# A change to a kernel

A Trainium2 kernel in raw Bass. Each change is traced through the code before it is run; then its result is given, and at the end why.

## The inputs

From the reference program:

~~~python
kernel_name = 'mk_cond_resid_d1_seqx_r2_3a38c0'
_drawn_inputs = setup_inputs
def setup_inputs(seed: int=0):
    np.random.seed(seed)
    _w = jnp.asarray
    def _rec_inputs():
        import jax
        import jax.numpy as jnp
        _rk = jax.random.key(seed)
        x = -0.0003929 + 0.9999 * jax.random.normal(jax.random.fold_in(_rk, 1), (8, 1024, 512), jnp.float32)
        _lenS = 1024 - jax.random.randint(jax.random.fold_in(_rk, 7), (8,), 0, max(1, 1024 // 4) + 1, jnp.int32)
        _lenS2 = 1024 - jax.random.randint(jax.random.fold_in(_rk, 8), (8,), 0, max(1, 1024 // 4) + 1, jnp.int32)
        itok_BxS_2_50255 = jax.random.randint(jax.random.fold_in(_rk, 11), (8, 1024), 2, 25128, jnp.int32)
        cond_1024 = -0.00920427 + 1.00102 * jax.random.normal(jax.random.fold_in(_rk, 12), (8, 512), jnp.float32)
        return (x, itok_BxS_2_50255, cond_1024)
    x, itok_BxS_2_50255, cond_1024 = _rec_inputs()
    def _L0_cond_setup():
        import jax, jax.numpy as jnp
        import numpy as np
        HASH_PRIME = 5099
        MIN_CAPACITY = 4
        key = jax.random.key(seed)
        ks = jax.random.split(key, 8)
        B, T, D, F, E = (8, 1024, 512, 1024, 16)
        return {'x': jax.random.normal(ks[0], (B, T, D), dtype=jnp.float32), 'token_ids': jax.random.randint(ks[1], (B, T), 0, 50257, dtype=jnp.int32), 'shift_state': jax.random.normal(ks[2], (B, D), dtype=jnp.float32), 'time_maa_k': jax.random.uniform(ks[3], (D,), dtype=jnp.float32), 'time_maa_r': jax.random.uniform(ks[4], (D,), dtype=jnp.float32), 'w_recept': jax.random.normal(ks[5], (D, D), dtype=jnp.float32) * 0.02, 'w_key': jax.random.normal(ks[6], (E, D, F), dtype=jnp.float32) * 0.02, 'w_value': jax.random.normal(ks[7], (E, F, D), dtype=jnp.float32) * 0.02}
    _L0_cond_all = _L0_cond_setup()
    _L0_cond_in = {k: v for k, v in _L0_cond_all.items() if k in ('time_maa_k', 'time_maa_r', 'w_recept', 'w_key', 'w_value')}
    del _L0_cond_all
    return {'x': x, 'itok_BxS_2_50255': itok_BxS_2_50255, 'cond_1024': cond_1024, 'L0_cond_time_maa_k': _L0_cond_in['time_maa_k'], 'L0_cond_time_maa_r': _L0_cond_in['time_maa_r'], 'L0_cond_w_recept': _L0_cond_in['w_recept'], 'L0_cond_w_key': _L0_cond_in['w_key'], 'L0_cond_w_value': _L0_cond_in['w_value']}
def setup_inputs(seed=0):
    import zlib
    import numpy as np
    out = dict(_drawn_inputs(seed))
    spreads = {}
    factors = {'cond_1024': 8.0, 'L0_cond_time_maa_r': 8.0, 'L0_cond_w_recept': 6.101}
    for name, (base, spread) in spreads.items():
        noise = np.random.default_rng([zlib.crc32(name.encode()), seed]).standard_normal(out[name].shape)
        drawn = base * np.exp(spread * noise) if base else spread * noise
        out[name] = jnp.asarray(drawn.astype(out[name].dtype))
    for name, factor in factors.items():
        out[name] = (out[name] * factor).astype(out[name].dtype)
    return out
~~~

## The kernel

This version passes the check below. Parts that the changes do not touch are left out, as marked.

~~~python
import math
from contextlib import ExitStack
import concourse.bass as bass
from concourse import mybir
F32 = mybir.dt.float32
F32R = mybir.dt.float32r
BF16 = mybir.dt.bfloat16
I32 = mybir.dt.int32
ALU = mybir.AluOpType
ACT = mybir.ActivationFunctionType
AX_X = mybir.AxisListType.X
HASH_PRIME = 5099
P = 128
RAW_SLOTS = 3
H_SLOTS = 3
X_SLOTS = 3
BLOCK = 32
MIX_SLOTS = 5
JB = 2
def moe_token_shift(nc, x, pairs, xs_t, ids, maa_k, maa_r, w_recept_t, w_key, w_value, out, gates):
    B, T = ids.shape
    E, D, F = w_key.shape
    N = B * T
    C = N // E
    J = N // P
    ST = C // P
    A = N // P
    G = N // C
    Q = P // BLOCK
    DQ = D // Q
    SB = C // BLOCK
    GB = T // C
    JG = J // JB
    KD, KF = D // P, F // P
    assert E & (E - 1) == 0 and E * C == N and T & (T - 1) == 0 and T % J == 0 and T % C == 0
    assert D == 512 and F == 2 * D and ST == KD == Q == 4 and KF == 8 and G == 16
    assert DQ == KD * BLOCK
    unhash = pow(HASH_PRIME, -1, E)
    CHUNK = F
    FPC = CHUNK // D
    NCH = KD + KF // FPC
    N_CONST = 8
    PE_COUNT, PE_DROP, PE_INVERT, PE_SPREAD = 12, 22, 41, 44
    DVE_ROUTE = (6, 8, 14, 16, 18, 19, 24, 25, 26, 28, 29, 30, 32, 33, 34, 36, 37, 42, 45)
    HALF = C // 2
    WARM = 8
    BANKS = 7
    SIG_AFTER = [(KD + 1, KD + 2, KD + 3, KD + 3)] + [
        tuple(g * KD + a for a in (KD + 2, KD + 2, KD + 3, KD + 3)) for g in range(1, G)]
    FIRST_XK = (60, 61, 62, 63)
    FIRST_KEY = (46, 49, 52, 55)
    TAIL = ((0, D // 2), (D // 2, D))
    with ExitStack() as ctx:
        def sb(name, shape, dt):
            return ctx.enter_context(nc.sbuf_tensor(name, shape, dt))
        def psum(name):
            return ctx.enter_context(nc.psum_tensor(name, [P, 512], F32))
        def sem(name):
            return ctx.enter_context(nc.semaphore(name))
        ident = sb("ident", [P, P], F32)
        maar = sb("maar", [P, KD], F32)
        keep_r = sb("keep_r", [P, KD], F32)
        maak = sb("maak", [P, KD], F32)
        sigmoid_table = sb("sigmoid_table", [P, 1], F32)
        mask = sb("mask", [P, A], F32)
        row_tok = sb("row_tok", [P, A], I32)
        row_pair = sb("row_pair", [P, E * SB], I32)
        raw = sb("raw", [P, RAW_SLOTS, CHUNK], F32)
        gate = sb("gate", [P, ST, D], F32)
        phase1_words = []
        with ExitStack() as phase1:
            def p1(name, shape, dt=F32):
                phase1_words.append(math.prod(shape[1:]))
                return phase1.enter_context(nc.sbuf_tensor(name, shape, dt))
            xT = p1("xT", [P, X_SLOTS, KD, 1 + C])
            wr_raw = p1("wr_raw", [P, KD, D])
            wr_hi = p1("wr_hi", [P, KD, D], F32R)
            wr_lo = p1("wr_lo", [P, KD, D], F32R)
            mix = p1("mix", [P, MIX_SLOTS, C])
            xr_hi = p1("xr_hi", [P, 2, KD, C], F32R)
            xr_lo = p1("xr_lo", [P, 2, KD, C], F32R)
        pair_odd = sb("pair_odd", [P, SB, 2 * DQ], F32)
        wv_hi = sb("wv_hi", [P, KF, D], F32R)
        wv_lo = sb("wv_lo", [P, KF, D], F32R)
        hid = sb("hid", [P, H_SLOTS, C], F32)
        h_hi = sb("h_hi", [P, KF, C], F32R)
        h_lo = sb("h_lo", [P, KF, C], F32R)
        sb("phase1_rest", [P, sum(phase1_words) - 4 * KF * C - H_SLOTS * C - SB * 2 * DQ], F32)
        with ExitStack() as routing:
            def rt(name, shape, dt=F32):
                return routing.enter_context(nc.sbuf_tensor(name, shape, dt))
            residue = rt("residue", [P, E], I32)
            residue_b = rt("residue_b", [P, E], BF16)
            segment = rt("segment", [P, E, J], BF16)
            onehot = rt("onehot", [P, E, J], BF16)
            cum = rt("cum", [P, E, J])
            prod = rt("prod", [P, E, J])
            tri = rt("tri", [P, P], BF16)
            ones = rt("ones", [P, P], BF16)
            totals = rt("totals", [P, E], BF16)
            drop_total = rt("drop_total", [P, 1], BF16)
            index_b = rt("index_b", [P, P, JB], BF16)
            index_j = rt("index_j", [P, J], BF16)
            oh_b = rt("oh_b", [P, JG, P, JB], BF16)
            oh_a = rt("oh_a", [P, JG, A, JB], BF16)
            oh_aw = rt("oh_aw", [P, JG, 2, A, JB], BF16)
            b_b = rt("b_b", [P, J], BF16)
            a_b = rt("a_b", [P, J], BF16)
            wide = {name: rt(name, [P, J], dt) for name, dt in (
                ("id_i", I32), ("id_low", I32), ("id_low_b", BF16), ("e_i", I32), ("e_f", F32),
                ("slot_keep", F32), ("within", F32), ("keep", F32), ("drop", F32), ("drop_cum", F32),
                ("drop_rank", F32), ("slot_drop", F32), ("slot_diff", F32), ("slot_i", I32),
                ("b_i", I32), ("a_i", I32), ("ones_j", F32))}
            slot_base = rt("slot_base", [P, E])
            off = rt("off", [P, E])
            filled = rt("filled", [P, E])
            empty = rt("empty", [P, E])
            empty_incl = rt("empty_incl", [P, E])
            empty_excl = rt("empty_excl", [P, E])
            lane = rt("lane", [P, 1])
            slot_pos = rt("slot_pos", [P, ST])
            select = rt("select", [P, Q, Q, BLOCK])
            lane_i = rt("lane_i", [P, 1], I32)
            quarter_i = rt("quarter_i", [P, 1], I32)
            quarter = rt("quarter", [P, 1])
            tok_j = rt("tok_j", [P, A])
            tok_f = rt("tok_f", [P, A])
            zeros = rt("zeros", [P, P + C], BF16)
        id_i = wide["id_i"][:, :]
        wk_hi = sb("wk_hi", [P, KD, F], F32R)
        wk_lo = sb("wk_lo", [P, KD, F], F32R)
        xrow = sb("xrow", [P, ST, D], F32)
        pair_even = sb("pair_even", [P, SB, 2 * DQ], F32)
        prev_t = sb("prev_t", [P, 2, C], F32)
        cur_t = sb("cur_t", [P, 2, C], F32)
        xk_hi = sb("xk_hi", [P, KD, C], F32R)
        xk_lo = sb("xk_lo", [P, KD, C], F32R)
        pair = [pair_even, pair_odd]
        group_gate = [gate, wr_raw]
        acc = [psum(f"acc{i}") for i in range(BANKS)]
        rt_bank = psum("rt_bank")
        count_ps = rt_bank[:, 0:2 * E]
        drop_ps = rt_bank[:, 2 * E:2 * E + 1]
        inv_ps = rt_bank[:, P:P + 2 * A]
        tok_ps = rt_bank[:, 2 * P:2 * P + Q * A]
        def receptance_bank(g, t):
            return acc[(g * ST + t) % BANKS]
        def up_bank(e, m):
            return acc[(G * ST + e * (KF + ST) + m) % BANKS]
        def down_bank(e, t):
            return up_bank(e, KF + t)
        s_ids = sem("s_ids")
        s_maak = sem("s_maak")
        s_wrec = [sem(f"s_wrec{k}") for k in range(KD)]
        s_mix_left = sem("s_mix_left")
        s_maar = sem("s_maar")
        s_x_left = sem("s_x_left")
        s_zeros = sem("s_zeros")
        s_keep = sem("s_keep")
        s_left = sem("s_left")
        s_hi_left = sem("s_hi_left")
        s_lo_left = sem("s_lo_left")
        s_term = sem("s_term")
        s_raw = [sem(f"s_raw{i}") for i in range(RAW_SLOTS)]
        s_x = [[sem(f"s_x{b}{k}") for k in range(KD)] for b in range(X_SLOTS)]
        s_store = [[sem(f"s_store{b}{t}") for t in range(ST)] for b in range(2)]
        s_cur = [sem(f"s_cur{t}") for t in range(ST)]
        s_pair = [sem(f"s_pair{b}") for b in range(2)]
        s_gat = [sem(f"s_gat{t}") for t in range(ST)]
        s_scat = [sem(f"s_scat{t}") for t in range(ST)]
        s_zero = sem("s_zero")
        s_ident = sem("s_ident")
        s_table = sem("s_table")
        s_const = sem("s_const")
        s_index = sem("s_index")
        s_route = sem("s_route")
        s_totals = sem("s_totals")
        s_drops = sem("s_drops")
        s_count = sem("s_count")
        s_oh = sem("s_oh")
        s_inv = sem("s_inv")
        s_tok = sem("s_tok")
        s_spread = sem("s_spread")
        s_rows = sem("s_rows")
# ... lines 185 to 210 left out
            def load_group(g, k):
                if g >= X_SLOTS:
                    sp.wait_ge(s_mix, KD * (g - X_SLOTS) + k + 1)
                first = g * C + g // GB
                rows = slice(k * P, (k + 1) * P)
                if g == 0 and k == 0:
                    sp.dma_start(xT[:, 0, 0, 1 + HALF:1 + C], xs_t[rows, 1 + HALF:1 + C]).then_inc(
                        s_x[0][0], 16)
                else:
                    sp.dma_start(xT[:, g % X_SLOTS, k, :],
                                 xs_t[rows, first:first + 1 + C]).then_inc(s_x[g % X_SLOTS][k], 16)
            def store_gates(g):
                for t in range(ST):
                    sp.wait_ge(s_sig, g * ST + t + 1)
                    sp.dma_start(gates[g * C + t * P:g * C + (t + 1) * P, :],
                                 group_gate[g % 2][:, t, :]).then_inc(s_store[g % 2][t], 16)
            key = w_key.rearrange("e (k p) f -> e k p f", p=P)
            value = w_value.rearrange("e (c i p) d -> e c p i d", p=P, i=FPC)
            def load_weight(n):
                e, c = divmod(n, NCH)
                if n >= RAW_SLOTS:
                    sp.wait_ge(s_wlo, n - RAW_SLOTS + 1)
                slot = raw[:, n % RAW_SLOTS, :]
                if c < KD:
                    sp.dma_start(slot, key[e, c]).then_inc(s_raw[n % RAW_SLOTS], 16)
                else:
                    sp.dma_start(slot.rearrange("p (i d) -> p i d", i=FPC),
                                 value[e, c - KD]).then_inc(s_raw[n % RAW_SLOTS], 16)
            def load_w_recept(k):
                sp.dma_start(wr_raw[:, k, :], w_recept_t[k * P:(k + 1) * P, :]).then_inc(s_wrec[k], 16)
# ... lines 241 to 257 left out
                    for k in range(KD):
                        load_group(g + X_SLOTS, k)
                for c in range(KD):
                    if FIRST_KEY[c] // KD == g:
                        load_weight(RAW_SLOTS + c)
                store_gates(g)
            for n in range(RAW_SLOTS + KD, E * NCH):
                load_weight(n)
            for t in range(ST - 1):
                sp.wait_ge(s_scat[t], 16 * E)
            sp.wait_ge(s_scat[ST - 1], 16 * (E - 1 + len(TAIL)))
        @block.gpsimd
        def _(pool):
            small_ints = {"allow_small_or_imprecise_dtypes": True}
            pool.memset(ident[:, :], 0.0).then_inc(s_zero, 1)
            pool.wait_ge(s_zero, 1)
            pool.affine_select(out=ident[:, :], in_=ident[:, :], compare_op=ALU.not_equal, fill=1.0,
                               base=0, pattern=[[-1, P]], channel_multiplier=1).then_inc(s_ident, 1)
            pool.iota(residue[:, :], [[unhash, E]], base=0, channel_multiplier=0).then_inc(s_table, 1)
            pool.wait_ge(s_maar, 16)
            pool.tensor_scalar(keep_r[:, :], maar[:, :], -1.0, 1.0, ALU.mult, ALU.add).then_inc(s_keep, 1)
            pool.wait_ge(s_mix_left, 1)
            pool.tensor_copy(xr_hi[:, 0, 0, 0:HALF], mix[:, 0, 0:HALF]).then_inc(s_hi_left, 1)
            pool.wait_ge(s_mix, 1)
            pool.tensor_copy(xr_hi[:, 0, 0, HALF:C], mix[:, 0, HALF:C]).then_inc(s_hi_right, 1)
            pool.memset(segment[:, :, :], 1.0).then_inc(s_zero, 1)
            pool.wait_ge(s_zero, 2)
            pool.memset(segment[:, :, 0:1], 0.0).then_inc(s_table, 1)
            pool.memset(tri[:, :], 1.0).then_inc(s_zero, 1)
            pool.memset(ones[:, :], 1.0).then_inc(s_const, 1)
            pool.wait_ge(s_zero, 3)
            pool.affine_select(out=tri[:, :], in_=tri[:, :], compare_op=ALU.is_gt, fill=0.0,
                               base=0, pattern=[[1, P]], channel_multiplier=-1).then_inc(s_const, 1)
            pool.iota(slot_base[:, :], [[C, E]], base=-1, channel_multiplier=0,
                      **small_ints).then_inc(s_const, 1)
            pool.memset(wide["ones_j"][:, :], 1.0).then_inc(s_const, 1)
            pool.iota(lane[:, :], [[0, 1]], base=0, channel_multiplier=1,
                      **small_ints).then_inc(s_const, 1)
            pool.iota(lane_i[:, :], [[0, 1]], base=0, channel_multiplier=1).then_inc(s_const, 1)
            pool.iota(slot_pos[:, :], [[P, ST]], base=0, channel_multiplier=1,
                      **small_ints).then_inc(s_const, 1)
            pool.iota(index_j[:, :], [[1, J]], base=0, channel_multiplier=0,
                      **small_ints).then_inc(s_const, 1)
            pool.iota(index_b[:, :, :], [[1, P], [0, JB]], base=0, channel_multiplier=0,
                      **small_ints).then_inc(s_index, 1)
            def gather(table, e, t, rows, dst, s):
                a = e * ST + t
                pool.indirect_dma_start(dst, None, table,
                                        bass.IndirectOffsetOnAxis(rows[:, a:a + 1], 0)).then_inc(s, 16)
            def gather_cur(e, t):
                if e > 0:
                    pool.wait_ge(s_scat[t], 16 * e)
                gather(x, e, t, row_tok, xrow[:, t, :], s_cur[t])
            def gather_gate(e, t):
                if e > 0:
                    pool.wait_ge(s_res, (e - 1) * ST + t + 1)
                gather(gates, e, t, row_tok, gate[:, t, :], s_gat[t])
            def gather_pairs(e):
                if e >= 2:
                    pool.wait_ge(s_block, 2 * KD * (e - 1))
                for i in range(SB):
                    a = e * SB + i
                    pool.indirect_dma_start(pair[e % 2][:, i, :], None, pairs,
                                            bass.IndirectOffsetOnAxis(row_pair[:, a:a + 1], 0)).then_inc(
                                                s_pair[e % 2], 16)
            def scatter(e, t):
                a = e * ST + t
                pool.wait_ge(s_res, e * ST + t + 1)
                pool.indirect_dma_start(out, bass.IndirectOffsetOnAxis(row_tok[:, a:a + 1], 0),
                                        xrow[:, t, :], None).then_inc(s_scat[t], 16)
            def scatter_tail(part):
                lo, hi = TAIL[part]
                t = ST - 1
                a = E * ST - 1
                pool.wait_ge(s_res, E * ST + part)
                pool.indirect_dma_start(out, bass.IndirectOffsetOnAxis(row_tok[:, a:a + 1], 0),
                                        xrow[:, t, lo:hi], None,
                                        element_offset=lo).then_inc(s_scat[t], 16)
            pool.wait_ge(s_rows, 1)
# ... lines 337 to 363 left out
        def weight_dst(n, key, value):
            c = n % NCH
            return key[:, c, :] if c < KD else value[:, (c - KD) * FPC:(c - KD + 1) * FPC, :].rearrange(
                "p i d -> p (i d)")
        @block.scalar
        def _(act):
            def term(n):
                g, k = divmod(n, KD)
                first = HALF if n == 0 else 0
                act.wait_ge(s_x[g % X_SLOTS][k], 16 * (g // X_SLOTS + 1))
                if n == 0:
                    act.wait_ge(s_keep, 1)
                if n >= MIX_SLOTS:
                    act.wait_ge(s_rlo, n - MIX_SLOTS + 1)
                act.activation(mix[:, n % MIX_SLOTS, first:C], xT[:, g % X_SLOTS, k, 1 + first:1 + C],
                               ACT.Copy, scale=keep_r[:, k:k + 1]).then_inc(s_term, 1)
            def split_xr(n):
                g, k = divmod(n, KD)
                act.wait_ge(s_mix, n + 1)
                if g >= 2:
                    act.wait_ge(s_R, ST * (g - 1))
                act.copy(xr_hi[:, g % 2, k, :], mix[:, n % MIX_SLOTS, :]).then_inc(s_rhi, 1)
            def sigmoid(g, t):
                act.wait_ge(s_R, g * ST + t + 1)
                if g == 1 and t == 0:
                    act.wait_ge(s_wrlo, KD)
                if g > 1:
                    act.wait_ge(s_store[g % 2][t], 16 * (g // 2))
                act.activation(group_gate[g % 2][:, t, :], receptance_bank(g, t)[:, :], ACT.Sigmoid).then_inc(s_sig, 1)
# ... lines 393 to 405 left out
            def split_xk(e, k):
                act.wait_ge(s_xk, e * KD + k + 1)
                if e > 0:
                    act.wait_ge(s_U, KF * e)
                act.copy(xk_hi[:, k, :], prev_t[:, k % 2, :]).then_inc(s_xhi, 1)
            def relu(n):
                act.wait_ge(s_U, n + 1)
                if n >= H_SLOTS:
                    act.wait_ge(s_hlo, n - H_SLOTS + 1)
                act.activation(hid[:, n % H_SLOTS, :], up_bank(*divmod(n, KF))[:, :], ACT.Relu).then_inc(s_relu, 1)
            def split_hidden(n):
                act.wait_ge(s_sq, n + 1)
                act.copy(h_hi[:, n % KF, :], hid[:, n % H_SLOTS, :]).then_inc(s_hhi, 1)
            def split_w_recept(k):
                act.wait_ge(s_wrec[k], 16)
                act.copy(wr_hi[:, k, :], wr_raw[:, k, :]).then_inc(s_wrhi, 1)
# ... lines 422 to 463 left out
        def _(dve):
            steps = [0]
            v = {name: t[:, :] for name, t in wide.items()}
            def step(ins, read_next=True):
                steps[0] += 1
                ins.then_inc(s_route, 1)
                if read_next:
                    dve.wait_ge(s_route, steps[0])
            def over_j(w):
                return w[:, :].unsqueeze(2).to_broadcast([P, w.shape[1], J])
            def over(w, n):
                return w.unsqueeze(1).to_broadcast([P, n, w.shape[1]])
            def by_group(w, n):
                return w.rearrange("p (g i) -> p g i", i=JB).unsqueeze(2).to_broadcast(
                    [P, w.shape[1] // JB, n, JB])
            def each_group(w, n):
                return w.unsqueeze(1).to_broadcast([P, n, w.shape[1], JB])
            def by_slots(w):
                return w[:, :, :].rearrange("p e j -> p j e")
            def routing():
                dve.wait_ge(s_table, 1)
                step(dve.tensor_scalar(residue[:, :], residue[:, :], E - 1, None, ALU.bitwise_and))
                step(dve.tensor_copy(residue_b[:, :], residue[:, :]), False)
                dve.wait_ge(s_ids, 16)
                step(dve.tensor_scalar(v["id_low"], v["id_i"], E - 1, None, ALU.bitwise_and))
                step(dve.tensor_copy(v["id_low_b"], v["id_low"]))
                step(dve.tensor_tensor(onehot[:, :, :], over(v["id_low_b"], E), over_j(residue_b),
                                       ALU.is_equal))
                yield
                dve.wait_ge(s_table, 2)
                dve.wait_ge(s_const, N_CONST)
                step(dve.tensor_tensor_scan(cum[:, :, :].rearrange("p e j -> p (e j)"),
                                            segment[:, :, :].rearrange("p e j -> p (e j)"),
                                            onehot[:, :, :].rearrange("p e j -> p (e j)"), 0.0,
                                            ALU.mult, ALU.add))
                dve.tensor_copy(totals[:, :], cum[:, :, J - 1]).then_inc(s_totals, 1)
                step(dve.tensor_scalar(v["e_i"], v["id_low"], HASH_PRIME % E, None, ALU.mult))
                step(dve.tensor_scalar(v["e_i"], v["e_i"], E - 1, None, ALU.bitwise_and))
                step(dve.tensor_copy(v["e_f"], v["e_i"]), False)
                yield
                dve.wait_ge(s_count, 1)
                step(dve.tensor_tensor(off[:, :], count_ps[:, 0:E], slot_base[:, :], ALU.add), False)
                step(dve.tensor_scalar(filled[:, :], count_ps[:, E:2 * E], float(C), None, ALU.min))
                step(dve.tensor_tensor(cum[:, :, :], cum[:, :, :], over_j(off), ALU.add), False)
                step(dve.tensor_scalar(empty[:, :], filled[:, :], -1.0, float(C), ALU.mult, ALU.add))
                yield
                step(dve.tensor_tensor(prod[:, :, :], cum[:, :, :], onehot[:, :, :], ALU.mult), False)
                step(dve.tensor_tensor_scan(empty_incl[:, :], v["ones_j"][:, 0:E], empty[:, :], 0.0,
                                            ALU.mult, ALU.add))
                yield
                step(dve.tensor_reduce(v["slot_keep"], by_slots(prod), AX_X, ALU.add), False)
                step(dve.tensor_tensor(empty_excl[:, :], empty_incl[:, :], empty[:, :], ALU.subtract))
                yield
                step(dve.scalar_tensor_tensor(v["within"], v["e_f"], -float(C), v["slot_keep"],
                                              ALU.mult, ALU.add))
                step(dve.tensor_scalar(v["drop"], v["within"], float(C), None, ALU.is_ge))
                step(dve.tensor_tensor_scan(v["drop_cum"], v["ones_j"], v["drop"], 0.0, ALU.mult,
                                            ALU.add))
                dve.tensor_copy(drop_total[:, :], v["drop_cum"][:, J - 1:J]).then_inc(s_drops, 1)
                step(dve.tensor_scalar(v["keep"], v["within"], float(C), None, ALU.is_lt), False)
                yield
                dve.wait_ge(s_count, 2)
                step(dve.tensor_scalar(v["drop_rank"], v["drop_cum"], drop_ps[:, 0:1], -1.0,
                                       ALU.add, ALU.add))
                step(dve.tensor_tensor(prod[:, :, :], over(v["drop_rank"], E), over_j(empty_excl),
                                       ALU.is_ge))
                yield
                step(dve.tensor_tensor(prod[:, :, :], prod[:, :, :], over_j(filled), ALU.mult))
                yield
                step(dve.tensor_reduce(v["slot_drop"], by_slots(prod), AX_X, ALU.add))
                yield
                step(dve.tensor_tensor(v["slot_drop"], v["slot_drop"], v["drop_rank"], ALU.add))
                step(dve.tensor_tensor(v["slot_diff"], v["slot_keep"], v["slot_drop"], ALU.subtract))
                step(dve.tensor_tensor(v["slot_diff"], v["slot_diff"], v["keep"], ALU.mult))
                step(dve.tensor_tensor(v["slot_i"], v["slot_diff"], v["slot_drop"], ALU.add))
                step(dve.tensor_scalar(v["a_i"], v["slot_i"], P.bit_length() - 1, None,
                                       ALU.logical_shift_right), False)
                step(dve.tensor_scalar(v["b_i"], v["slot_i"], P - 1, None, ALU.bitwise_and))
                step(dve.tensor_copy(a_b[:, :], v["a_i"]), False)
                step(dve.tensor_copy(b_b[:, :], v["b_i"]))
                yield
                dve.wait_ge(s_index, 1)
                for q in range(4):
                    js = slice(q * J // 4, (q + 1) * J // 4)
                    gs = slice(q * JG // 4, (q + 1) * JG // 4)
                    step(dve.tensor_tensor(oh_b[:, gs, :, :], by_group(b_b[:, js], P),
                                           each_group(index_b[:, :, :], JG // 4), ALU.is_equal), q == 3)
                    yield
                step(dve.tensor_tensor(oh_a[:, :, :, :], by_group(a_b[:, :], A),
                                       each_group(index_b[:, 0:A, :], JG), ALU.is_equal))
                yield
                step(dve.tensor_scalar(oh_aw[:, :, 0, :, :], oh_a[:, :, :, :], lane[:, 0:1], None,
                                       ALU.mult), False)
                yield
                dve.tensor_tensor(oh_aw[:, :, 1, :, :], oh_a[:, :, :, :], by_group(index_j[:, :], A),
                                  ALU.mult).then_inc(s_oh, 1)
                step(dve.tensor_tensor(mask[:, :].rearrange("p (e t) -> p e t", t=ST),
                                       slot_pos[:, :].unsqueeze(1).to_broadcast([P, E, ST]),
                                       filled[:, :].unsqueeze(2).to_broadcast([P, E, ST]), ALU.is_lt),
                     False)
                yield
                dve.wait_ge(s_ident, 1)
                step(dve.tensor_copy(select[:, :, :, :],
                                     ident[:, :].rearrange("p (b r) -> p b r", b=Q).unsqueeze(2)
                                     .to_broadcast([P, Q, Q, BLOCK])), False)
                dve.wait_ge(s_inv, 1)
                step(dve.tensor_copy(tok_j[:, :], inv_ps[:, A:2 * A]))
                dve.scalar_tensor_tensor(tok_f[:, :], inv_ps[:, 0:A], float(J), tok_j[:, :],
                                         ALU.mult, ALU.add).then_inc(s_tok, 1)
                dve.wait_ge(s_tok, 1)
                step(dve.tensor_copy(row_tok[:, :], tok_f[:, :]))
                step(dve.tensor_scalar(quarter_i[:, :], lane_i[:, :], BLOCK.bit_length() - 1, None,
                                       ALU.logical_shift_right))
                step(dve.tensor_copy(quarter[:, :], quarter_i[:, :]))
                yield
                dve.wait_ge(s_spread, 1)
                dve.tensor_scalar(row_pair[:, :].rearrange("p (a b) -> p b a", b=Q),
                                  tok_ps[:, :].rearrange("p (b a) -> p b a", b=Q), float(Q),
                                  quarter[:, 0:1], ALU.mult, ALU.add).then_inc(s_rows, 1)
                yield
            def mix_left():
                slot = mix[:, 0, 0:HALF]
                before, here = xT[:, 0, 0, 0:HALF], xT[:, 0, 0, 1:1 + HALF]
                factor = maar[:, 0:1]
                dve.wait_ge(s_x_left, 16)
                dve.tensor_tensor(slot, before, here, ALU.subtract).then_inc(s_left, 1)
                dve.wait_ge(s_left, 1)
                dve.wait_ge(s_maar, 16)
                dve.scalar_tensor_tensor(slot, slot, factor, here, ALU.mult, ALU.add).then_inc(s_mix_left, 1)
            def split_left():
                dve.wait_ge(s_hi_left, 1)
                dve.tensor_tensor(xr_lo[:, 0, 0, 0:HALF], mix[:, 0, 0:HALF],
                                  xr_hi[:, 0, 0, 0:HALF].bitcast(F32), ALU.subtract).then_inc(s_lo_left, 1)
            def mix_xr(n):
                g, k = divmod(n, KD)
                first = HALF if n == 0 else 0
                slot = mix[:, n % MIX_SLOTS, first:C]
                dve.wait_ge(s_term, n + 1)
                dve.scalar_tensor_tensor(slot, xT[:, g % X_SLOTS, k, first:C], maar[:, k:k + 1],
                                         slot, ALU.mult, ALU.add).then_inc(s_mix, 1)
            def split_xr(n):
                g, k = divmod(n, KD)
                first = HALF if n == 0 else 0
                if n == 0:
                    dve.wait_ge(s_hi_right, 1)
                else:
                    dve.wait_ge(s_rhi, n)
                dve.tensor_tensor(xr_lo[:, g % 2, k, first:C], mix[:, n % MIX_SLOTS, first:C],
                                  xr_hi[:, g % 2, k, first:C].bitcast(F32),
                                  ALU.subtract).then_inc(s_rlo, 1)
            def split_weight(n):
                dve.wait_ge(s_whi, n + 1)
                dve.tensor_tensor(weight_dst(n, wk_lo, wv_lo), raw[:, n % RAW_SLOTS, :],
                                  weight_dst(n, wk_hi, wv_hi).bitcast(F32), ALU.subtract).then_inc(s_wlo, 1)
            def mix_xk(e, c):
# ... lines 619 to 624 left out
                for half, dst in enumerate((prev, cur)):
                    first = half * DQ + c * BLOCK
                    dve.transpose(dst.rearrange("p (s r) -> p s r", r=BLOCK),
                                  pair[e % 2][:, :, first:first + BLOCK]).then_inc(s_block, 1)
                dve.wait_ge(s_block, 2 * n + 2)
                dve.tensor_tensor(prev, prev, cur, ALU.subtract).then_inc(s_xdiff, 1)
                dve.wait_ge(s_xdiff, n + 1)
                dve.scalar_tensor_tensor(prev, prev, maak[:, c:c + 1], cur,
                                         ALU.mult, ALU.add).then_inc(s_xk, 1)
            def split_xk(e, k):
                dve.wait_ge(s_xhi, e * KD + k + 1)
                dve.tensor_tensor(xk_lo[:, k, :], prev_t[:, k % 2, :], xk_hi[:, k, :].bitcast(F32),
                                  ALU.subtract).then_inc(s_xlo, 1)
            def square(n):
                dve.wait_ge(s_relu, n + 1)
                h = hid[:, n % H_SLOTS, :]
                dve.tensor_tensor(h, h, h, ALU.mult).then_inc(s_sq, 1)
            def split_hidden(n):
                dve.wait_ge(s_hhi, n + 1)
                dve.tensor_tensor(h_lo[:, n % KF, :], hid[:, n % H_SLOTS, :],
                                  h_hi[:, n % KF, :].bitcast(F32), ALU.subtract).then_inc(s_hlo, 1)
            def result(e, t):
                n = e * ST + t
                dve.wait_ge(s_D, n + 1)
                dve.wait_ge(s_gat[t], 16 * (e + 1))
                dve.wait_ge(s_cur[t], 16 * (e + 1))
                dve.scalar_tensor_tensor(gate[:, t, :], down_bank(e, t)[:, :], mask[:, n:n + 1], gate[:, t, :],
                                         ALU.mult, ALU.mult).then_inc(s_y, 1)
                dve.wait_ge(s_y, n + 1)
                dve.tensor_tensor(xrow[:, t, :], gate[:, t, :], xrow[:, t, :], ALU.add).then_inc(s_res, 1)
            def split_w_recept(k):
                dve.wait_ge(s_wrhi, k + 1)
                dve.tensor_tensor(wr_lo[:, k, :], wr_raw[:, k, :], wr_hi[:, k, :].bitcast(F32),
                                  ALU.subtract).then_inc(s_wrlo, 1)
            def result_tail(part):
# ... lines 660 to 667 left out
                dve.scalar_tensor_tensor(gate[:, t, lo:hi], bank[:, 0:hi - lo], mask[:, n:n + 1],
                                         gate[:, t, lo:hi], ALU.mult, ALU.mult).then_inc(s_y, 1)
                dve.wait_ge(s_y, n + 1 + part)
                dve.tensor_tensor(xrow[:, t, lo:hi], gate[:, t, lo:hi], xrow[:, t, lo:hi],
                                  ALU.add).then_inc(s_res, 1)
            route = routing()
            dve.memset(zeros[:, :], 0.0).then_inc(s_zeros, 1)
# ... lines 675 to 687 left out
            for r in range(KD, G * KD):
# ... lines 689 to 693 left out
                if r in FIRST_KEY:
                    split_weight(FIRST_KEY.index(r))
                if r in DVE_ROUTE:
                    next(route)
                if r == FIRST_XK[0]:
# ... lines 699 to 743 left out
        def _(pe):
            def triple(bank, hi, lo, m_hi, m_lo, first, last):
                pe.matmul(bank, hi, m_hi, start=first, stop=False)
                pe.matmul(bank, hi, m_lo, start=False, stop=False)
                return pe.matmul(bank, lo, m_hi, start=False, stop=last)
            def warm():
                pe.wait_ge(s_zeros, 1)
                for i in range(WARM):
                    pe.matmul(rt_bank[:, :], zeros[:, 0:P], zeros[:, P:P + C], start=True, stop=True)
            def first_pass(k, tiles, stationary, moving, first=False):
                for t in tiles:
                    pe.matmul(receptance_bank(0, t)[:, :], stationary[:, 0, k, t * P:(t + 1) * P], moving[:, k, :],
                              start=first, stop=False)
            def receptance_left():
                left, right = range(0, ST // 2), range(ST // 2, ST)
# ... lines 759 to 767 left out
                first_pass(0, right, xr_hi, wr_lo)
                pe.wait_ge(s_rlo, 1)
                first_pass(0, right, xr_lo, wr_hi)
            def receptance_passes(k):
                pe.wait_ge(s_wrhi, k + 1)
                pe.wait_ge(s_rhi, k)
                first_pass(k, range(ST), xr_hi, wr_hi)
                pe.wait_ge(s_rlo, k + 1)
                first_pass(k, range(ST), xr_lo, wr_hi)
                pe.wait_ge(s_wrlo, k + 1)
                first_pass(k, range(ST), xr_hi, wr_lo)
            def receptance(g, k):
                pe.wait_ge(s_rlo, g * KD + k + 1)
                if g == 0:
                    pe.wait_ge(s_wrlo, k + 1)
                for t in range(ST):
                    if k == 0 and g * ST + t >= BANKS:
                        pe.wait_ge(s_sig, g * ST + t - BANKS + 1)
                    rows = slice(t * P, (t + 1) * P)
                    mm = triple(receptance_bank(g, t)[:, :], xr_hi[:, g % 2, k, rows], xr_lo[:, g % 2, k, rows],
                                wr_hi[:, k, :], wr_lo[:, k, :], k == 0, k == KD - 1)
                    if k == KD - 1:
                        mm.then_inc(s_R, 1)
            def count():
                pe.wait_ge(s_totals, 1)
                pe.matmul(count_ps[:, 0:E], tri[:, :], totals[:, :], start=True, stop=True)
                pe.matmul(count_ps[:, E:2 * E], ones[:, :], totals[:, :], start=True,
                          stop=True).then_inc(s_count, 1)
            def count_drops():
                pe.wait_ge(s_drops, 1)
                pe.matmul(drop_ps[:, 0:1], tri[:, :], drop_total[:, :], start=True,
                          stop=True).then_inc(s_count, 1)
            def invert():
                pe.wait_ge(s_oh, 1)
                for j in range(J):
                    jg, i = divmod(j, JB)
                    mm = pe.matmul(inv_ps[:, 0:2 * A], oh_b[:, jg, :, i],
                                   oh_aw[:, jg, :, :, i].rearrange("p h a -> p (h a)"),
                                   start=(j == 0), stop=(j == J - 1))
                mm.then_inc(s_inv, 1)
            def spread():
                pe.wait_ge(s_tok, 1)
                for b in range(Q):
                    mm = pe.matmul(tok_ps[:, b * A:(b + 1) * A],
                                   select[:, b, :, :].rearrange("p q r -> p (q r)"), tok_f[:, :],
                                   start=True, stop=True)
                mm.then_inc(s_spread, 1)
            def up(e, m):
                n = e * KF + m
                if m == BANKS:
                    pe.wait_ge(s_relu, e * KF + 1)
                elif e == 0:
                    pe.wait_ge(s_sig, G * ST + m - BANKS + 1)
                elif m < BANKS - ST:
                    pe.wait_ge(s_relu, (e - 1) * KF + KF + ST - BANKS + m + 1)
                else:
                    pe.wait_ge(s_y, (e - 1) * ST + m - (BANKS - ST) + 1)
                cols = slice(m * P, (m + 1) * P)
                for k in range(KD):
                    if m == 0:
                        pe.wait_ge(s_wlo, e * NCH + k + 1)
                        pe.wait_ge(s_xlo, e * KD + k + 1)
                    mm = triple(up_bank(e, m)[:, :], wk_hi[:, k, cols], wk_lo[:, k, cols], xk_hi[:, k, :],
                                xk_lo[:, k, :], k == 0, k == KD - 1)
                mm.then_inc(s_U, 1)
            def down(e, t, ks):
                if ks[0] == 0:
                    pe.wait_ge(s_relu, e * KF + KF + t - BANKS + 1)
                rows = slice(t * P, (t + 1) * P)
                for k in ks:
                    if t == 0:
                        if k % FPC == 0:
                            pe.wait_ge(s_wlo, e * NCH + KD + k // FPC + 1)
                        pe.wait_ge(s_hlo, e * KF + k + 1)
                    mm = triple(down_bank(e, t)[:, :], h_hi[:, k, rows], h_lo[:, k, rows], wv_hi[:, k, :], wv_lo[:, k, :],
                                k == 0, k == KF - 1)
                if ks[-1] == KF - 1:
                    mm.then_inc(s_D, 1)
            def down_tail(part):
                lo, hi = TAIL[part]
                t = ST - 1
                bank = down_bank(E - 1, t + part)
                pe.wait_ge(s_relu, (E - 1) * KF + KF + t + part - BANKS + 1)
                rows = slice(t * P, (t + 1) * P)
                for k in range(KF):
                    mm = triple(bank[:, 0:hi - lo], h_hi[:, k, rows], h_lo[:, k, rows],
                                wv_hi[:, k, lo:hi], wv_lo[:, k, lo:hi], k == 0, k == KF - 1)
                mm.then_inc(s_D, 1)
            warm()
            for g in range(G):
                for k in range(KD):
# ... lines 859 to 862 left out
                    else:
                        receptance(g, k)
                    for part, at in ((count, PE_COUNT), (count_drops, PE_DROP),
                                     (invert, PE_INVERT), (spread, PE_SPREAD)):
                        if g * KD + k == at:
                            part()
# ... lines 869 to 880 left out
def kernel(**inputs):
# ... lines 882 to 888 left out
    B, T, D = x.shape
    E, _, F = w_key.shape
    xs = _np.concatenate([cond[:, None, :], x], axis=1)
    q, c, r = P // BLOCK, D // P, BLOCK
    arrays = {
        "x": _np.ascontiguousarray(x).reshape(B * T, D),
# ... lines 895 to 906 left out
    }
    nc = _bacc.Bacc("TRN2", target_bir_lowering=False, num_devices=1)
    args = [nc.dram_tensor(name, a.shape, _mybir.dt.from_np(a.dtype), kind="ExternalInput").ap()
            for name, a in arrays.items()]
    out = nc.dram_tensor("out", (B * T, D), _mybir.dt.float32, kind="ExternalOutput").ap()
    gates = nc.dram_tensor("gates", (B * T, D), _mybir.dt.float32, kind="Internal").ap()
# ... lines 913 to 916 left out
~~~

## The check

Each version is built for the chip and then run in the instruction-level simulator with its race detector on. The run must end, and the outputs must be finite and agree with the reference within bounds. A version can fail by a data race, a semaphore race, a deadlock, NaN or inf, wrong values, a read of memory that it has not written, or a refusal by the build. The simulator fills memory that was never written with NaN and refuses most reads of bytes that still belong to an earlier tile.

## Change 1, to the kernel above

~~~diff
--- before.py
+++ after.py
@@ -39,9 +39,12 @@
     CHUNK = F
     FPC = CHUNK // D
     NCH = KD + KF // FPC
-    N_CONST = 8
-    PE_COUNT, PE_DROP, PE_INVERT, PE_SPREAD = 12, 22, 41, 44
-    DVE_ROUTE = (6, 8, 14, 16, 18, 19, 24, 25, 26, 28, 29, 30, 32, 33, 34, 36, 37, 42, 45)
+    N_CONST = 7
+    EXP_BASE = 63
+    TOKEN_SHIFT = 23 - (J.bit_length() - 1)
+    TOKEN_BASE = EXP_BASE * J
+    PE_COUNT, PE_DROP, PE_INVERT, PE_SPREAD = 12, 22, 40, 43
+    DVE_ROUTE = (6, 8, 14, 16, 18, 19, 24, 25, 26, 28, 29, 30, 32, 33, 34, 36, 41, 44)
     HALF = C // 2
     WARM = 8
     BANKS = 7
@@ -100,10 +103,11 @@
             totals = rt("totals", [P, E], BF16)
             drop_total = rt("drop_total", [P, 1], BF16)
             index_b = rt("index_b", [P, P, JB], BF16)
-            index_j = rt("index_j", [P, J], BF16)
+            token_bits = rt("token_bits", [P, J], I32)
+            token_b = rt("token_b", [P, J], BF16)
             oh_b = rt("oh_b", [P, JG, P, JB], BF16)
             oh_a = rt("oh_a", [P, JG, A, JB], BF16)
-            oh_aw = rt("oh_aw", [P, JG, 2, A, JB], BF16)
+            oh_aw = rt("oh_aw", [P, JG, A, JB], BF16)
             b_b = rt("b_b", [P, J], BF16)
             a_b = rt("a_b", [P, J], BF16)
             wide = {name: rt(name, [P, J], dt) for name, dt in (
@@ -117,14 +121,14 @@
             empty = rt("empty", [P, E])
             empty_incl = rt("empty_incl", [P, E])
             empty_excl = rt("empty_excl", [P, E])
-            lane = rt("lane", [P, 1])
             slot_pos = rt("slot_pos", [P, ST])
-            select = rt("select", [P, Q, Q, BLOCK])
+            select = rt("select", [P, Q, Q, BLOCK], BF16)
             lane_i = rt("lane_i", [P, 1], I32)
             quarter_i = rt("quarter_i", [P, 1], I32)
             quarter = rt("quarter", [P, 1])
-            tok_j = rt("tok_j", [P, A])
-            tok_f = rt("tok_f", [P, A])
+            tok_b = rt("tok_b", [P, A], BF16)
+            tok_i = rt("tok_i", [P, A], I32)
+            pair_i = rt("pair_i", [P, Q * A], I32)
             zeros = rt("zeros", [P, P + C], BF16)
         id_i = wide["id_i"][:, :]
         wk_hi = sb("wk_hi", [P, KD, F], F32R)
@@ -141,7 +145,7 @@
         rt_bank = psum("rt_bank")
         count_ps = rt_bank[:, 0:2 * E]
         drop_ps = rt_bank[:, 2 * E:2 * E + 1]
-        inv_ps = rt_bank[:, P:P + 2 * A]
+        inv_ps = rt_bank[:, P:P + A]
         tok_ps = rt_bank[:, 2 * P:2 * P + Q * A]
         def receptance_bank(g, t):
             return acc[(g * ST + t) % BANKS]
@@ -291,13 +295,11 @@
             pool.iota(slot_base[:, :], [[C, E]], base=-1, channel_multiplier=0,
                       **small_ints).then_inc(s_const, 1)
             pool.memset(wide["ones_j"][:, :], 1.0).then_inc(s_const, 1)
-            pool.iota(lane[:, :], [[0, 1]], base=0, channel_multiplier=1,
-                      **small_ints).then_inc(s_const, 1)
             pool.iota(lane_i[:, :], [[0, 1]], base=0, channel_multiplier=1).then_inc(s_const, 1)
             pool.iota(slot_pos[:, :], [[P, ST]], base=0, channel_multiplier=1,
                       **small_ints).then_inc(s_const, 1)
-            pool.iota(index_j[:, :], [[1, J]], base=0, channel_multiplier=0,
-                      **small_ints).then_inc(s_const, 1)
+            pool.iota(token_bits[:, :], [[1, J]], base=TOKEN_BASE,
+                      channel_multiplier=J).then_inc(s_const, 1)
             pool.iota(index_b[:, :, :], [[1, P], [0, JB]], base=0, channel_multiplier=0,
                       **small_ints).then_inc(s_index, 1)
             def gather(table, e, t, rows, dst, s):
@@ -552,10 +554,10 @@
                 step(dve.tensor_tensor(oh_a[:, :, :, :], by_group(a_b[:, :], A),
                                        each_group(index_b[:, 0:A, :], JG), ALU.is_equal))
                 yield
-                step(dve.tensor_scalar(oh_aw[:, :, 0, :, :], oh_a[:, :, :, :], lane[:, 0:1], None,
-                                       ALU.mult), False)
-                yield
-                dve.tensor_tensor(oh_aw[:, :, 1, :, :], oh_a[:, :, :, :], by_group(index_j[:, :], A),
+                step(dve.tensor_scalar(token_bits[:, :], token_bits[:, :], TOKEN_SHIFT, None,
+                                       ALU.logical_shift_left))
+                step(dve.tensor_copy(token_b[:, :], token_bits[:, :].bitcast(F32)))
+                dve.tensor_tensor(oh_aw[:, :, :, :], oh_a[:, :, :, :], by_group(token_b[:, :], A),
                                   ALU.mult).then_inc(s_oh, 1)
                 step(dve.tensor_tensor(mask[:, :].rearrange("p (e t) -> p e t", t=ST),
                                        slot_pos[:, :].unsqueeze(1).to_broadcast([P, E, ST]),
@@ -567,18 +569,19 @@
                                      ident[:, :].rearrange("p (b r) -> p b r", b=Q).unsqueeze(2)
                                      .to_broadcast([P, Q, Q, BLOCK])), False)
                 dve.wait_ge(s_inv, 1)
-                step(dve.tensor_copy(tok_j[:, :], inv_ps[:, A:2 * A]))
-                dve.scalar_tensor_tensor(tok_f[:, :], inv_ps[:, 0:A], float(J), tok_j[:, :],
-                                         ALU.mult, ALU.add).then_inc(s_tok, 1)
-                dve.wait_ge(s_tok, 1)
-                step(dve.tensor_copy(row_tok[:, :], tok_f[:, :]))
+                step(dve.tensor_scalar(tok_i[:, :], inv_ps[:, :].bitcast(I32), TOKEN_SHIFT, None,
+                                       ALU.logical_shift_right))
+                dve.tensor_copy(tok_b[:, :], inv_ps[:, :]).then_inc(s_tok, 1)
+                step(dve.tensor_scalar(row_tok[:, :], tok_i[:, :], -TOKEN_BASE, None, ALU.add), False)
                 step(dve.tensor_scalar(quarter_i[:, :], lane_i[:, :], BLOCK.bit_length() - 1, None,
                                        ALU.logical_shift_right))
-                step(dve.tensor_copy(quarter[:, :], quarter_i[:, :]))
+                step(dve.tensor_scalar(quarter[:, :], quarter_i[:, :], float(-Q * TOKEN_BASE), None, ALU.add))
                 yield
                 dve.wait_ge(s_spread, 1)
+                step(dve.tensor_scalar(pair_i[:, :], tok_ps[:, :].bitcast(I32), TOKEN_SHIFT, None,
+                                       ALU.logical_shift_right))
                 dve.tensor_scalar(row_pair[:, :].rearrange("p (a b) -> p b a", b=Q),
-                                  tok_ps[:, :].rearrange("p (b a) -> p b a", b=Q), float(Q),
+                                  pair_i[:, :].rearrange("p (b a) -> p b a", b=Q), float(Q),
                                   quarter[:, 0:1], ALU.mult, ALU.add).then_inc(s_rows, 1)
                 yield
             def mix_left():
@@ -801,15 +804,14 @@
                 pe.wait_ge(s_oh, 1)
                 for j in range(J):
                     jg, i = divmod(j, JB)
-                    mm = pe.matmul(inv_ps[:, 0:2 * A], oh_b[:, jg, :, i],
-                                   oh_aw[:, jg, :, :, i].rearrange("p h a -> p (h a)"),
+                    mm = pe.matmul(inv_ps[:, :], oh_b[:, jg, :, i], oh_aw[:, jg, :, i],
                                    start=(j == 0), stop=(j == J - 1))
                 mm.then_inc(s_inv, 1)
             def spread():
                 pe.wait_ge(s_tok, 1)
                 for b in range(Q):
                     mm = pe.matmul(tok_ps[:, b * A:(b + 1) * A],
-                                   select[:, b, :, :].rearrange("p q r -> p (q r)"), tok_f[:, :],
+                                   select[:, b, :, :].rearrange("p q r -> p (q r)"), tok_b[:, :],
                                    start=True, stop=True)
                 mm.then_inc(s_spread, 1)
             def up(e, m):
~~~

### Trace

1. The diff by hunk.
   - Constants: `N_CONST` 8 to 7; `EXP_BASE`, `TOKEN_SHIFT`, `TOKEN_BASE` added; `PE_INVERT`/`PE_SPREAD` 41/44 to 40/43; `DVE_ROUTE` loses one entry.
   - Buffers: `index_j`, `lane`, `tok_j`, `tok_f` go; `token_bits`, `token_b`, `tok_b`, `tok_i`, `pair_i` come; `oh_aw` halves; `select` becomes BF16.
   - PSUM: `inv_ps` narrows to A columns of `rt_bank`.
   - Pool: two iotas removed, one added on `s_const`.
   - DVE: one token product instead of two; decoding by shifts; the wait on `s_tok` goes.
   - PE: `invert` and `spread` take the new operands.

2. Encoding. N = 8192, J = A = 64, JG = 32, `TOKEN_SHIFT` = 23 - 6 = 17, `TOKEN_BASE` = 63 * 64 = 4032. The iota writes 4032 + 64p + j. Token 0 gives 4032 << 17, which is exponent field 63 and mantissa 0. Token 100 gives 4132 = 64 * 64 + 36: exponent 64, top mantissa bits 36. Token 8191 gives 12223 = 190 * 64 + 63, shifted about 1.60e9, below 2^31. Exponents 63 to 190 are normal and finite, and six mantissa bits fit BF16's seven, so `token_b` is exact.

3. Does the matrix path keep the bits? `oh_a * token_b` is 0 or the value. In `invert` each slot (b, a) receives one nonzero product over 64 j's and 128 partitions if slots are a permutation. The routing fills `empty` slots with dropped tokens, so all 8192 slots are hit once. The rest are zeros, so FP32 accumulation changes nothing. `spread` multiplies by a one-hot BF16 `select`; `tok_b` is an exact cast. Largest value is below 2^64; no inf.

4. Decoding. `inv_ps` bits >> 17 give 4032 + token, and adding -4032 gives the token; arithmetic is exact below 2^24. For pairs: 4 * (4032 + token) + (quarter - 16128) = 4 * token + quarter, at most 48892 before the subtraction, exact. The Trainium skill's page on DVE scalar operands states that logical shifts work on raw 32-bit lanes, so the bitcast reads lose nothing. Each instruction has a single PSUM input, int32 outputs go to SBUF, and 4-byte alignment holds.

5. `s_const`: increments remaining are ones, tri, slot_base, ones_j, lane_i, slot_pos, token_bits: seven. `wait_ge(s_const, N_CONST)` asks seven, so `token_bits` is written before the DVE shifts it. The copy to `token_b` and the product each follow a `step` that waits.

6. Shapes. `by_group(token_b, A)` is [P, 32, 64, 2], equal to `oh_a` and `oh_aw`. `oh_aw[:, jg, :, i]` is [P, 64] with step 2, and `inv_ps` is [P, 64]. First j = 0 uses jg 0, i 0; middle j = 33 uses 16, 1; last j = 63 uses 31, 1. They agree.

7. Removed wait on `s_tok`: what did it protect? It covered `tok_f` before `row_tok`. Now `row_tok` reads `tok_i`, whose `step` waits `s_route`. That same wait covers the earlier unread-next `select` step, because `steps[0]` counts it. So `select` is complete before `tok_b` raises `s_tok`, and PE's `wait_ge(s_tok, 1)` covers both operands. The `tok_i` read of `rt_bank` is complete too, and `tok_b`'s read finishes with its increment, so `spread` cannot collide with them in the bank. The `row_tok` step without a wait is covered by the next one, before `s_rows`. `pair_i` waits on `s_spread` and then on its own step.

8. Yields: onehot, e_f, empty, scan, empty_excl, keep, is_ge, times filled, slot_drop, b_b, four quarters, oh_a make 15; mask, quarter, row_pair make 18. `DVE_ROUTE` has 18 entries. `s_oh` comes at r = 36, the `s_inv` wait at 41, the `s_spread` wait at 44.

9. Deadlock from the earlier schedule? `invert` now follows `receptance(10, 0)`, whose t = 3 needs `s_sig` >= 43 - 7 + 1 = 37, that is sigmoid(9, 0). `SIG_AFTER[9][0]` = 36 + 6 = 42, while DVE stands at r = 41. If ACT's item 42 needed a `mix_xr` that DVE issues only after its wait at r = 41, this would be a cycle. The ACT loop and the opening of the DVE loop are left out. The passing kernel decides it: there `spread` followed item 44 = `receptance(11, 0)`, needing sigmoid(10, 0) with `SIG_AFTER` 46, while DVE stood at r = 45. That is the identical relation shifted by four, with the same group phase, and it completed. The printed per-item waits are periodic in g; `FIRST_KEY` begins only at 46.

10. New `spread` at 43 follows `receptance(10, 3)`: bank waits occur only at k = 0, so it needs `s_rlo` 44, DVE's `split_xr(43)`, while DVE waits at r = 44. Old `invert` at 41 with DVE at 42, and old `spread` at 44 with 45, required the same lag of one. PE waits for `s_tok` from r = 41 there, and `s_inv` comes from item 40; the chain has no back edge.

11. Space shrinks by over 8 KiB, but later tensors share the routing bytes, so overlaps move. Approximate offsets: `token_bits` 13.4K and `oh_b` to 30.2K; `oh_a` to 38.4K; `oh_aw` to 46.6K; `wide` to 51.2K; `select`, `tok_b`, `tok_i`, `pair_i` to 54.0K; `zeros` to 55.3K. Later: `wk_hi`/`wk_lo` to 32.8K, `xrow` to 41.0K, `pair_even` to 45.1K, `prev_t` to 49.2K, `cur_t` to 53.2K, then `xk_hi`.

12. Are reuses ordered? `xrow` and `pair_even` are filled by Pool after `s_rows`, which follows `s_inv`, hence after PE's reads of `oh_a`/`oh_aw` bytes. `wide`, `select` and `tok_b` now lie partly under `prev_t`/`cur_t`, written by DVE from r = 60, after its `s_spread` wait. `zeros` and `pair_i` touch `xk_hi`, written after `s_xk`. `token_bits`, last read at r = 36, lies under chunk 3 of `wk_hi`, next to `oh_b` and `index_b`; its key is at 55. The exact ACT placement is unseen, though ACT depends on later `s_mix` values.

13. Forecast: a pass. The riskiest new access is the one-hot matmul over bit-encoded tokens followed by `inv_ps[:, :].bitcast(I32)`, closed by exact BF16 values and by `dve.wait_ge(s_inv, 1)`. The remaining doubt is a schedule cycle in unseen loops at item 40, which the earlier item 44 argues against.

Verdict before the run: it passes the check (chance of passing: 88 in 100).

### Result

The version passed the check. It also gave the right result on a Trainium2 chip.

## Why change 1 passed

A near version deadlocked:

~~~text
DeadlockException: Deadlock detected!
simulate(): machine quiescent with 53 timeline(s) still parked — deadlock:
  core 0 I-2579: parked on SemWait { wait: SyncWait { sync_type: semaphore, id: 165, ant_name: Some("s_rows"), wait_mode: sem_ge_imm, wait_value: Some(1), wait_reg: None }, receive_overhead_ns: 8 }
  core 0 I-259: parked on SemWait { wait: SyncWait { sync_type: semaphore, id: 175, ant_name: Some("s_wlo"), wait_mode: sem_ge_imm, wait_value: Some(1), wait_reg: None }, receive_overhead_ns: 0 }
[cut]
~~~

From that version to this one:

~~~diff
--- before.py
+++ after.py
@@ -560,5 +560,4 @@
                 dve.tensor_tensor(oh_aw[:, :, :, :], oh_a[:, :, :, :], by_group(token_b[:, :], A),
                                   ALU.mult).then_inc(s_oh, 1)
-                yield
                 step(dve.tensor_tensor(mask[:, :].rearrange("p (e t) -> p e t", t=ST),
                                        slot_pos[:, :].unsqueeze(1).to_broadcast([P, E, ST]),
~~~

The easiest place to break was the number of `next(route)` calls against the segments of `routing()`. The change cuts `DVE_ROUTE` from 19 entries to 18. It also removes the `yield` between the old products `oh_aw[:, :, 0, :, :]` and `oh_aw[:, :, 1, :, :]`, and puts none after the new single product. The body now has 18 yields: 10 through `b_b`, four quarters, `oh_a`, mask, `quarter`, `row_pair`. The entry 44 therefore issues the last segment, whose final line ends in `.then_inc(s_rows, 1)`.

The near version kept a `yield` after the product, giving 19. By the printed code its 18 entries then stop at `quarter`, and no printed call issues `row_pair`. That fits the message: `s_rows` is parked at 1. The same `yield` moves the `s_inv` wait and `s_tok` from entry 41 to 44, behind `PE_SPREAD` 43. The second parked wait, `s_wlo` at 1, fits `load_weight(3)` or `up(0, 0)`. Why `s_wlo` had not risen is not settled by the printed lines and the cut message. The rule, that each entry issues one segment, comes from the code.

The values hold because every code 4032 to 12223 is an exact BF16 number after the shift.

The trace in hindsight. The forecast was right. Step 8 decided it, counting 18 yields against 18 entries; step 13 ranked other risks above that.

Step 11, "shrinks by over 8 KiB": unpadded, the net saving is 8,068 bytes, under 8,192.

Step 11, "`pair_even` to 45.1K": it holds 16 * 256 * 4 = 16,384 bytes, reaching about 57.3K.

Step 12, "partly under `prev_t`/`cur_t`" and "`zeros` and `pair_i` touch `xk_hi`": routing ends near 55.3K, so these lie under `pair_even`. Pool fills that only after `s_rows`, which follows `s_spread` and the last read of `pair_i`, so the reuse still holds.

Step 12, "PE's reads of `oh_a`/`oh_aw` bytes": PE reads `oh_b` and `oh_aw`. `oh_a` is read by DVE, last in the product that raises `s_oh`, so that order holds too.

Steps 9, 10 and 12 leaned on unprinted loops; the pass settles the schedule doubt for this version in the simulator, and the separate chip run gave the right result.

To carry over. When a change merges work inside a generator that a fixed list of loop indices advances, recount its yields against the list, and confirm that the last entry still issues the segment that raises the final semaphore.
